# A change to a kernel

A Trainium2 kernel in raw Bass for eight cores. Each change is traced through the code before it is run; then its result is given, and at the end why.

## The inputs

From the reference program:

~~~python
kernel_name = 'mk_seq_postln_d1_jaxref_1024_6d8f92'
def setup_inputs(seed: int = 0):
    np.random.seed(seed)
    _w = jnp.asarray
    def _L0_attn_setup():
        import jax, jax.numpy as jnp
        import numpy as np
        import math
        B, S, DM, H = (4, 4096, 1024, 16)
        HD = DM // H
        key = jax.random.key(seed)
        ks = jax.random.split(key, 5)
        def xavier(k, shape):
            bound = math.sqrt(6.0 / (shape[0] + shape[1]))
            return jax.random.uniform(k, shape, jnp.float32, -bound, bound)
        return {'x': jax.random.normal(ks[0], (B, S, DM), jnp.float32), 'Wq': xavier(ks[1], (DM, DM)), 'Wk': xavier(ks[2], (DM, DM)), 'Wv': xavier(ks[3], (DM, DM)), 'Wfc': xavier(ks[4], (DM, DM))}
    _L0_attn_in = _L0_attn_setup()
    def _L0_ffn_setup():
        import jax, jax.numpy as jnp
        import numpy as np
        B, S, DIM = (4, 4096, 1024)
        BASE_COUPLING = 0.1
        NUM_CYCLES = 3
        def _gelu(x):
            return jax.nn.gelu(x, approximate=False)
        def _coupling_net(h, w1, b1, w2, b2, w3, b3, w4, b4):
            h = _gelu(h @ w1 + b1)
            h = _gelu(h @ w2 + b2)
            h = _gelu(h @ w3 + b3)
            return jax.nn.sigmoid(h @ w4 + b4)
        def _global_net(h, w1, b1, w2, b2, w3, b3):
            h = _gelu(h @ w1 + b1)
            h = _gelu(h @ w2 + b2)
            return jax.nn.sigmoid(h @ w3 + b3)
        def _twist(x):
            o_r, o_i, p_r, p_i = jnp.split(x, 4, axis=-1)
            return jnp.concatenate([p_r, -p_i, -o_r, o_i], axis=-1)
        key = jax.random.key(seed)
        ks = jax.random.split(key, 9)
        d = DIM
        def w(k, fan_in, fan_out):
            return jax.random.normal(k, (fan_in, fan_out), dtype=jnp.float32) / np.sqrt(fan_in).astype(np.float32)
        inp = {'x': jax.random.normal(ks[0], (B, S, d), dtype=jnp.float32)}
        cn_dims = [(d, d), (d, d // 2), (d // 2, d // 4), (d // 4, 1)]
        for i, (a, b) in enumerate(cn_dims):
            inp[f'cn_w{i + 1}'] = w(ks[1 + i], a, b)
            inp[f'cn_b{i + 1}'] = jnp.zeros((b,), dtype=jnp.float32)
        gc_dims = [(d, d // 2), (d // 2, d // 4), (d // 4, 1)]
        for i, (a, b) in enumerate(gc_dims):
            inp[f'gc_w{i + 1}'] = w(ks[5 + i], a, b)
            inp[f'gc_b{i + 1}'] = jnp.zeros((b,), dtype=jnp.float32)
        inp['adaptive_range'] = jnp.full((1,), 0.2, dtype=jnp.float32)
        return inp
    _L0_ffn_in = _L0_ffn_setup()
    _d = {
        "L0_attn_x": _L0_attn_in["x"],
        "L0_attn_Wq": _L0_attn_in["Wq"],
        "L0_attn_Wk": _L0_attn_in["Wk"],
        "L0_attn_Wv": _L0_attn_in["Wv"],
        "L0_attn_Wfc": _L0_attn_in["Wfc"],
        "L0_ffn_cn_w1": _L0_ffn_in["cn_w1"],
        "L0_ffn_cn_b1": _L0_ffn_in["cn_b1"],
        "L0_ffn_cn_w2": _L0_ffn_in["cn_w2"],
        "L0_ffn_cn_b2": _L0_ffn_in["cn_b2"],
        "L0_ffn_cn_w3": _L0_ffn_in["cn_w3"],
        "L0_ffn_cn_b3": _L0_ffn_in["cn_b3"],
        "L0_ffn_cn_w4": _L0_ffn_in["cn_w4"],
        "L0_ffn_cn_b4": _L0_ffn_in["cn_b4"],
        "L0_ffn_gc_w1": _L0_ffn_in["gc_w1"],
        "L0_ffn_gc_b1": _L0_ffn_in["gc_b1"],
        "L0_ffn_gc_w2": _L0_ffn_in["gc_w2"],
        "L0_ffn_gc_b2": _L0_ffn_in["gc_b2"],
        "L0_ffn_gc_w3": _L0_ffn_in["gc_w3"],
        "L0_ffn_gc_b3": _L0_ffn_in["gc_b3"],
        "L0_ffn_adaptive_range": _L0_ffn_in["adaptive_range"],
    }
    _x0 = _d["L0_attn_x"]
    _d["L0_attn_x"] = jax.random.normal(jax.random.fold_in(jax.random.key(seed), 1), (16, 2048, 1024), dtype=_x0.dtype)
    del _x0
    return _d
~~~

## The kernel

This version passes the check below. Parts that the changes do not touch are left out, as marked.

~~~python
import numpy as np
from contextlib import ExitStack
import concourse.bass as bass
import concourse.mybir as mybir
from concourse.bass_utils import run_bass_kernel_spmd
F32 = mybir.dt.float32
BF16 = mybir.dt.bfloat16
AF = mybir.ActivationFunctionType
ALU = mybir.AluOpType
AX = mybir.AxisListType
NCORES = 8
NTOK = 4096
D = 1024
NB = 8
NU = 128
NT = 32
LN_EPS = 1e-5
NEG = -1.0e30
LAG_S = 18
LAG_T = 19
LAG_FC = 23
LAG_X = 25
NSLOT = 151
QKV_ORD = {0: 0, 1: 1, 2: 2, 4: 3, 5: 4, 6: 5, 8: 6, 9: 7, 10: 8, 12: 9, 13: 10, 14: 11}
F_FIRST = {0: 2, 1: 1, 2: 1}
DENSE = []
SLOT_D = [[] for _ in range(NSLOT)]
IDX = {}
def add_dense(kind, a, c, slot=None):
    IDX[(kind, a, c)] = len(DENSE)
    if slot is not None:
        SLOT_D[slot].append(len(DENSE))
    DENSE.append((kind, a, c))
# ... lines 34 to 52 left out
N_ATT_DENSE = IDX[("Y", 1, 0)]
EVN, ADDN, BANK, PREV = [], [], [], []
# ... lines 55 to 62 left out
def build_nc():
    nc = bass.Bass("TRN2", target_bir_lowering=False)
    es = ExitStack()
    def din(name, shape):
        return nc.dram_tensor(name, shape, F32, kind="ExternalInput")
# ... lines 68 to 81 left out
    dout = nc.dram_tensor("out", [NTOK, D], F32, kind="ExternalOutput")
    sD_ = nc.dram_tensor("s_scr", [NT, 128, D], F32, kind="Internal")
    x1D = nc.dram_tensor("x1_scr", [NT, 128, D], BF16, kind="Internal")
    gD = nc.dram_tensor("g_scr", [NB, 1536], F32, kind="Internal")
    vD = nc.dram_tensor("v_scr", [2, 512, D], BF16, kind="Internal")
    BASE = (nc.sbuf_base + 63) // 64 * 64
    def at(name, cols, dtype, o):
        t = nc.alloc_sbuf_tensor_at(name, [128, cols], dtype, offset=BASE + o)
        assert BASE + o + cols * mybir.dt.size(dtype) <= nc.sbuf_top, name
        return t
# ... lines 92 to 98 left out
    QX = at("QX", 8192, BF16, 98304)
    KX = at("KX", 8192, BF16, 114688)
# ... lines 101 to 104 left out
    PT = [at("PT%d" % i, 512, BF16, 177408 + 1024 * i) for i in range(2)]
# ... lines 106 to 123 left out
    coef = [at("coef%d" % i, 20, F32, 29824 + 128 * i) for i in range(2)]
    ctmp = at("ctmp", 128, F32, 30080)
    yY = [at("Y0", 4096, F32, 147712), at("Y1", 4096, F32, 98304)]
    zZ = [at("Z0", 4096, F32, 81920), at("Z1", 4096, F32, 114688)]
    h1 = [at("h1%d" % i, 4096, BF16, 131072 + 8192 * i) for i in range(2)]
    h2 = at("h2", 2048, BF16, 164096)
    h3 = at("h3", 1024, BF16, 168192)
    th = at("th", 512, F32, 170240)
    tmp = [at("tmp%d" % i, 512, F32, 172288 + 2048 * i) for i in range(4)]
    tmv = [at("tmv%d" % i, 512, F32, o) for i, o in enumerate((205056, 207104, 30720))]
    G = [at("G%d" % i, 1536, F32, 49152 + 6144 * i) for i in range(2)]
    al2 = at("al2", 512, F32, 61440)
    be2 = at("be2", 512, F32, 63488)
    sL = [at("sL%d" % i, 1024, F32, 180480 + 4096 * i) for i in range(3)]
    oT = [at("oT%d" % i, 1024, F32, 192768 + 4096 * i) for i in range(3)]
    co = [209152]
    def col(name, cols, dtype):
        t = at(name, cols, dtype, co[0])
        co[0] += (cols * mybir.dt.size(dtype) + 31) // 32 * 32
        return t
    pk = col("pk_sb", 24, F32)
    st = col("st", NT * 12, F32)
# ... lines 146 to 156 left out
    def bank(name):
        return es.enter_context(nc.psum_tensor(name, [128, 512], F32))
    S = [bank("S0"), bank("S1")]
    TB = bank("T")
    AVB = bank("AV")
    XB = bank("X")
    DB = [bank("D0"), bank("D1"), bank("D2")]
# ... lines 164 to 167 left out
    def sem(name):
        return es.enter_context(nc.semaphore(name))
    def sems(name, k):
        return [sem(name + str(i)) for i in range(k)]
    sDN, sS, sT, sAV, sX, sL2, sL3, sL4, sGP = (
        sem(n) for n in ("sDN", "sS", "sT", "sAV", "sX", "sL2", "sL3", "sL4", "sGP"))
    sEXP, sEV, sPT, sAVe, sXe, sHA, sHB, sH2, sH3, sTH, sFA, sGA = (
        sem(n) for n in ("sEXP", "sEV", "sPT", "sAVe", "sXe", "sHA", "sHB", "sH2", "sH3",
                         "sTH", "sFA", "sGA"))
    sNM, sRC, sNORM, sAVo, sADD, sBN, sAG, sXB, sRED, sG, sM, sV, sA, sFN, sCO, sWN, sGC, sAB = (
        sem(n) for n in ("sNM", "sRC", "sNORM", "sAVo", "sADD", "sBN", "sAG", "sXB", "sRED",
                         "sG", "sM", "sV", "sA", "sFN", "sCO", "sWN", "sGC", "sAB"))
    sRS, sCF, sPAD = sem("sRS"), sem("sCF"), sem("sPAD")
    dXT, dWA, dQK, dVs, dVl = sems("dXT", 2), sems("dWA", 4), sems("dQK", 2), sems("dVs", 2), sems("dVl", 2)
    dXR, dSst, dX1, dX1L = sems("dXR", 2), sems("dSst", 2), sems("dX1", 2), sems("dX1L", 2)
    dSL, dO = sems("dSL", 3), sems("dO", 3)
    dMK, dID, dPK, dW1, dW2, dG, dGs = (sem(n) for n in ("dMK", "dID", "dPK", "dW1", "dW2", "dG", "dGs"))
    B1C, B2C, B3C, GB1, GB2 = 0, 8, 12, 15, 19
    def tensor_program(te):
        def scores(u):
            b, uu = divmod(u, 16)
# ... lines 189 to 201 left out
        def transposes(u):
            te.wait_ge(sNORM, u + 1)
            if u == 0:
                te.wait_ge(dID, 16)
            else:
                te.wait_ge(sPT, u)
            for g in range(4):
                mm = te.transpose(TBh[:, g * 128:(g + 1) * 128],
                                  Pn[u % 2][:, g * 128:(g + 1) * 128], ident[:, :])
            mm.then_inc(sT, 1)
        def weighted_sum(u):
# ... lines 213 to 218 left out
            if u >= 1:
                te.wait_ge(sAVe, u)
                te.wait_ge(sAVo, u)
            for g in range(4):
                mm = te.matmul(AVB[:, g * 128:(g + 1) * 128],
# ... lines 224 to 227 left out
        def x1_transposes(j):
            te.wait_ge(sXB, j + 1)
            if j >= 1:
                te.wait_ge(sXe, j)
            for k in range(8):
                mm = te.transpose(XBh[:, k * 128:(k + 1) * 128],
                                  x1b[j % 2][:, k * 128:(k + 1) * 128], ident[:, :])
            mm.then_inc(sX, 1)
        def dense(i):
            kind, a, c = DENSE[i]
            if PREV[i] is not None:
                te.wait_ge(sEV, EVN[PREV[i]])
                if ADDN[PREV[i]]:
                    te.wait_ge(sADD, ADDN[PREV[i]])
            if c == 0:
                if kind == "V":
                    te.wait_ge(dXT[a % 2], 16 * (a // 2 + 1))
                if kind in "VQK" and a == 0:
                    te.wait_ge(dWA["VQK".index(kind)], 16)
                if kind == "FC":
                    if a == 0:
                        te.wait_ge(dWA[3], 16)
                    te.wait_ge(sAVe, 4 * a + 4)
                    te.wait_ge(sAVo, 4 * a + 4)
                if kind == "Y":
                    te.wait_ge(dX1L[a % 2], 64 * (a // 2 + 1))
                    if a == 0:
                        te.wait_ge(dW1, 16)
                if kind == "Z" and a == 0:
                    te.wait_ge(sWN, 1)
            out = DB[BANK[i]][:, :]
            for k in range(8):
                if kind == "V":
                    l = xT[a % 2][:, k * 512 + (c // 2) * 128: k * 512 + (c // 2) * 128 + 128]
                    r = wv[:, k * 1024 + (c % 2) * 512: k * 1024 + (c % 2) * 512 + 512]
                elif kind == "FC":
                    l = attT[:, (a % 4) * 1024 + k * 128: (a % 4) * 1024 + k * 128 + 128]
                    r = wfc[:, k * 1024 + c * 512: k * 1024 + c * 512 + 512]
                else:
                    if kind == "Z" and k < 4:
                        l = w1n[:, k * 1024 + c * 128: k * 1024 + c * 128 + 128]
                    else:
                        w = {"Q": wq, "K": wk, "Y": w1, "Z": w1}[kind]
                        kk = k - 4 if kind == "Z" else k
                        l = w[:, kk * 1024 + c * 128: kk * 1024 + c * 128 + 128]
                    r = xT[a % 2][:, k * 512:(k + 1) * 512]
                mm = te.matmul(out, l, r, start=(k == 0), stop=(k == 7))
            mm.then_inc(sDN, 1)
        def layer2(q, ks):
            n, c = divmod(q, 3)
            if ks[0] == 0:
                if q == 0:
                    te.wait_ge(sEXP, NU)
                    te.wait_ge(sPT, NU)
                    te.wait_ge(sAVe, NU)
                    te.wait_ge(sAVo, NU)
                    te.wait_ge(dW2, 96)
                else:
                    te.wait_ge(sH2, 4 * q)
            if q == 1:
                te.wait_ge(sGA, 3)
            for k in ks:
                if c == 0:
                    te.wait_ge(sHA, 8 * n + k + 1)
                else:
                    te.wait_ge(sHB, 16 * n + 8 * (c - 1) + k + 1)
                for m in range(4):
                    mm = te.matmul(L2B[m][:, :], w2[:, k * 512 + m * 128: k * 512 + m * 128 + 128],
                                   h1[q % 2][:, k * 512:(k + 1) * 512],
                                   start=(k == 0), stop=(k == 7))
            if ks[-1] == 7:
                mm.then_inc(sL2, 1)
        def layer3(q):
            if q == 0:
                te.wait_ge(sXe, NT)
                te.wait_ge(sEV, EVN[N_ATT_DENSE - 1])
                te.wait_ge(sADD, 2 * NT)
            else:
                te.wait_ge(sTH, q)
            for k in range(4):
                te.wait_ge(sH2, 4 * q + k + 1)
                for m in range(2):
                    mm = te.matmul(L3B[m][:, :], w3[:, k * 256 + m * 128: k * 256 + m * 128 + 128],
                                   h2[:, k * 512:(k + 1) * 512], start=(k == 0), stop=(k == 3))
            mm.then_inc(sL3, 1)
        def layer4(q):
            te.wait_ge(sH3, 2 * q + 2)
            for k in range(2):
                mm = te.matmul(XB[:, :], w4[:, k * 128:(k + 1) * 128], h3[:, k * 512:(k + 1) * 512],
                               start=(k == 0), stop=(k == 1))
            mm.then_inc(sL4, 1)
        def global1():
            te.wait_ge(sGC, 1)
            te.wait_ge(sH2, 4)
            for m in range(4):
                for k in range(8):
                    mm = te.matmul(S[0][:, m * 2: m * 2 + 2], gw1[:, k * 512 + m * 128: k * 512 + m * 128 + 128],
                                   gc[:, k * 2: k * 2 + 2], start=(k == 0), stop=(k == 7))
            mm.then_inc(sGP, 1)
        def global2():
            te.wait_ge(sGA, 1)
            for m in range(2):
                for k in range(4):
                    mm = te.matmul(S[1][:, m * 2: m * 2 + 2], gw2[:, k * 256 + m * 128: k * 256 + m * 128 + 128],
                                   gh1[:, k * 2: k * 2 + 2], start=(k == 0), stop=(k == 3))
            mm.then_inc(sGP, 1)
        def global3():
            te.wait_ge(sGA, 2)
            for k in range(2):
                mm = te.matmul(TB[:, 0:2], gw3[:, k * 128:(k + 1) * 128], gh2[:, k * 2: k * 2 + 2],
                               start=(k == 0), stop=(k == 1))
            mm.then_inc(sGP, 1)
        for t in range(NSLOT):
# ... lines 341 to 352 left out
            if t == NSLOT - 3:
                dense(N_ATT_DENSE)
                layer2(0, range(8))
            if t >= LAG_X and (t - LAG_X) % 4 == 0 and (t - LAG_X) // 4 < NT:
                x1_transposes((t - LAG_X) // 4)
        for n in range(NB):
            q = 3 * n
            f = [IDX[("YZ"[i // 8], n + 1, i % 8)] for i in range(16)] if n + 1 < NB else []
            if n > 0:
                layer2(q, range(8))
                for i in f[0:1]:
                    dense(i)
                layer3(q)
                for i in f[1:2]:
                    dense(i)
                layer4(q)
                for i in f[2:4]:
                    dense(i)
                f = f[4:]
            else:
                dense(f[1])
                layer3(q)
                dense(f[2])
                global1()
                dense(f[3])
                global2()
                layer4(q)
                global3()
                dense(f[4])
                dense(f[5])
                f = f[6:]
            layer2(q + 1, range(0, 4))
            for i in f[0:1]:
                dense(i)
            layer2(q + 1, range(4, 8))
            for i in f[1:2]:
                dense(i)
            layer3(q + 1)
            for i in f[2:3]:
                dense(i)
            layer4(q + 1)
            gap = 4 if n > 0 else 2
            for i in f[3:3 + gap]:
                dense(i)
            f = f[3 + gap:]
            for j in range(4):
                layer2(q + 2, range(2 * j, 2 * j + 2))
                for i in f[j:j + 1]:
                    dense(i)
            for i in f[4:5]:
                dense(i)
            layer3(q + 2)
            layer4(q + 2)
    def scalar_program(a):
        def exps(u):
            a.wait_ge(sNM, u + 1)
            if u >= 3:
                a.wait_ge(sNORM, u - 2)
            for g in range(4):
                j = (u % 3) * 4 + g
                ins = a.activation(Pe[u % 3][:, g * 128:(g + 1) * 128], S[u % 2][:, g * 128:(g + 1) * 128],
                                   AF.Exp, bias=nm[:, j:j + 1], scale=1.0, accum_out=ls[:, j:j + 1])
            ins.then_inc(sEXP, 1)
        def evict(i):
            kind, b, c = DENSE[i]
            src = DB[BANK[i]][:, :]
            a.wait_ge(sDN, i + 1)
            if kind == "V":
                v = 4 * b + c // 2
                if v >= 2:
                    a.wait_ge(dVs[v % 2], 16 * (v // 2))
                a.activation(Vs[v % 2][:, (c % 2) * 512: (c % 2) * 512 + 512], src, AF.Copy).then_inc(sEV, 1)
            elif kind == "Q":
                if c == 0 and b >= 1:
                    a.wait_ge(dQK[1], 64 * b)
                a.activation(Qs[:, c * 512:(c + 1) * 512], src, AF.Copy, scale=0.125).then_inc(sEV, 1)
            elif kind == "K":
                a.activation(Ks[:, c * 512:(c + 1) * 512], src, AF.Copy).then_inc(sEV, 1)
            else:
                if b == 0 and kind == "Z":
                    a.wait_ge(dQK[1], 64 * NB)
                if b == 1:
                    a.wait_ge(sS, NU)
                if b >= 2:
                    a.wait_ge(sA, 16 * (b - 1))
                dst = (yY if kind == "Y" else zZ)[b % 2]
                a.activation(dst[:, c * 512:(c + 1) * 512], src, AF.Copy).then_inc(sEV, 1)
        def evict_pt(u):
            a.wait_ge(sT, u + 1)
            if u >= 2:
                a.wait_ge(sAV, u - 1)
            a.activation(PT[u % 2][:, :], TBh[:, 0:512], AF.Copy).then_inc(sPT, 1)
        def evict_even(u):
            j = u // 4
            a.wait_ge(sAV, u + 1)
            if u % 4 == 0 and j >= 4:
                a.wait_ge(sDN, IDX[("FC", j - 4, 1)] + 1)
            a.activation(bass.AP(attT, (j % 4) * 1024 + (u % 4) * 32, [[4096, 64], [8, 4], [128, 8], [1, 8]]),
                         bass.AP(AVB, 0, [[512, 64], [128, 4], [16, 8], [1, 8]]), AF.Copy).then_inc(sAVe, 1)
        def evict_x1(j):
            a.wait_ge(sX, j + 1)
            if j >= 2:
                a.wait_ge(sRED, j - 1)
                a.wait_ge(dX1[j % 2], 16 * (j // 2))
            a.activation(x1T[j % 2][:, :], XBh[:, :], AF.Copy).then_inc(sXe, 1)
        def gelu_first(n, k):
            q = 3 * n
            a.wait_ge(sEV, EVN[IDX[("Y", n, k)]])
            if q >= 2:
                a.wait_ge(sL2, q - 1)
            else:
                a.wait_ge(sAV, NU)
            a.activation(h1[q % 2][:, k * 512:(k + 1) * 512], yY[n % 2][:, k * 512:(k + 1) * 512],
                         AF.Gelu, bias=pk[:, B1C + k:B1C + k + 1]).then_inc(sHA, 1)
        def gelu_next(q, k):
            n, c = divmod(q, 3)
            u = 16 * n + 8 * (c - 1) + k
            a.wait_ge(sA, u + 1)
            if q >= 2:
                a.wait_ge(sL2, q - 1)
            a.activation(h1[q % 2][:, k * 512:(k + 1) * 512], tmp[k % 4][:, :],
                         AF.Gelu, bias=pk[:, B1C + k:B1C + k + 1]).then_inc(sHB, 1)
        def gelu2(q):
            a.wait_ge(sL2, q + 1)
            if q >= 1:
                a.wait_ge(sL3, q)
            for m in range(4):
                a.activation(h2[:, m * 512:(m + 1) * 512], L2B[m][:, :], AF.Gelu,
                             bias=pk[:, B2C + m:B2C + m + 1]).then_inc(sH2, 1)
        def gelu3(q):
            a.wait_ge(sL3, q + 1)
            if q >= 1:
                a.wait_ge(sL4, q)
            for m in range(2):
                a.activation(h3[:, m * 512:(m + 1) * 512], L3B[m][:, :], AF.Gelu,
                             bias=pk[:, B3C + m:B3C + m + 1]).then_inc(sH3, 1)
        def tanh(q):
            a.wait_ge(sL4, q + 1)
            if q >= 1:
                a.wait_ge(sG, q)
            if q == 0:
                a.wait_ge(sCO, 1)
            a.activation(th[:, :], XB[:, :], AF.Tanh, bias=cc[:, 0:1], scale=0.5).then_inc(sTH, 1)
        def final_a(j):
            n, i = divmod(j, 4)
            cf = coef[n % 2]
            a.wait_ge(sCF, n + 1)
            a.wait_ge(dSL[j % 3], 16 * (j // 3 + 1))
            if j >= 3:
                a.wait_ge(dO[j % 3], 32 * (j // 3))
            a.activation(oT[j % 3][:, 0:512], sL[j % 3][:, 0:512], AF.Identity,
                         bias=cf[:, 12 + i:13 + i], scale=cf[:, i:i + 1])
            a.activation(oT[j % 3][:, 512:1024], sL[j % 3][:, 512:1024], AF.Identity,
                         bias=cf[:, 16 + i:17 + i], scale=cf[:, i:i + 1]).then_inc(sFA, 1)
        def gelu_global(out, src, w, colbase):
            for m in range(w):
                ins = a.activation(out[:, m * 2:m * 2 + 2], src[:, m * 2:m * 2 + 2], AF.Gelu,
                                   bias=pk[:, colbase + m:colbase + m + 1])
            ins.then_inc(sGA, 1)
        for t in range(NSLOT):
# ... lines 513 to 527 left out
                    gelu_first(0, k)
            if t == NSLOT - 3:
                evict(N_ATT_DENSE)
            if t >= LAG_X and (t - LAG_X) % 4 == 0 and (t - LAG_X) // 4 < NT:
                evict_x1((t - LAG_X) // 4)
        for n in range(NB):
            q = 3 * n
            f = [IDX[("YZ"[i // 8], n + 1, i % 8)] for i in range(16)] if n + 1 < NB else []
            prev = [4 * (n - 1) + i for i in range(4)] if n > 0 else []
            gelu2(q)
            if n > 0:
                for i in f[0:1]:
                    evict(i)
                gelu3(q)
                for i in f[1:2]:
                    evict(i)
                tanh(q)
                for i in f[2:3]:
                    evict(i)
                gelu_next(q + 1, 0)
                for i in f[3:4]:
                    evict(i)
                f = f[4:]
            else:
                evict(f[1])
                gelu3(q)
                evict(f[2])
                a.wait_ge(sGP, 1)
                gelu_global(gh1, S[0], 4, GB1)
                evict(f[3])
                a.wait_ge(sGP, 2)
                gelu_global(gh2, S[1], 2, GB2)
                tanh(q)
                a.wait_ge(sGP, 3)
                a.activation(gth[:, :], TB[:, 0:2], AF.Tanh, bias=cc[:, 1:2], scale=0.5).then_inc(sGA, 1)
                evict(f[4])
                gelu_next(q + 1, 0)
                evict(f[5])
                f = f[6:]
            for k in range(1, 6):
                gelu_next(q + 1, k)
            for i in f[0:1]:
                evict(i)
            gelu_next(q + 1, 6)
            gelu_next(q + 1, 7)
            gelu2(q + 1)
            for j in prev[0:1]:
                final_a(j)
            for i in f[1:2]:
                evict(i)
            gelu3(q + 1)
            for i in f[2:3]:
                evict(i)
            tanh(q + 1)
            gap = 4 if n > 0 else 2
            g, f = f[3:3 + gap], f[3 + gap:]
            for j in prev[1:2]:
                final_a(j)
            for i in g[0:1]:
                evict(i)
            for j in prev[2:3]:
                final_a(j)
            for i in g[1:-1]:
                evict(i)
            gelu_next(q + 2, 0)
            gelu_next(q + 2, 1)
            if gap > 1:
                for i in g[-1:]:
                    evict(i)
            for k in range(2, 8):
                if n + 1 < NB and k % 2 == 0:
                    gelu_first(n + 1, k // 2 - 1)
                gelu_next(q + 2, k)
                if k % 2 == 1:
                    for i in f[k // 2 - 1: k // 2]:
                        evict(i)
            for i in f[3:4]:
                evict(i)
            gelu2(q + 2)
            for i in f[4:5]:
                evict(i)
            for j in prev[3:4]:
                final_a(j)
            gelu3(q + 2)
            tanh(q + 2)
            if n + 1 < NB:
                for k in range(3, 8):
                    gelu_first(n + 1, k)
        for i in range(4):
            final_a(4 * (NB - 1) + i)
    def vector_program(v):
        def negmax(u):
            v.wait_ge(sS, u + 1)
            if u >= 3:
                v.wait_ge(sEXP, u - 2)
            j = (u % 3) * 4
            v.tensor_reduce(nm[:, j:j + 4], S[u % 2][:, :].rearrange("p (g t) -> p g t", g=4),
                            AX.X, ALU.max, negate=True).then_inc(sNM, 1)
        def normalise(u):
            j = (u % 3) * 4
            v.wait_ge(sEXP, u + 1)
            v.reciprocal(rl[:, j:j + 4], ls[:, j:j + 4]).then_inc(sRC, 1)
            v.wait_ge(sRC, u + 1)
            if u >= 2:
                v.wait_ge(sT, u - 1)
            v.tensor_tensor(Pn[u % 2][:, :].rearrange("p (g t) -> p g t", g=4),
                            Pe[u % 3][:, :].rearrange("p (g t) -> p g t", g=4),
                            bass.AP(rl, j, [[12, 128], [1, 4], [0, 128]]), ALU.mult).then_inc(sNORM, 1)
        def evict_odd(u):
            j = u // 4
            v.wait_ge(sAVe, u + 1)
            if u % 4 == 0 and j >= 4:
                v.wait_ge(sDN, IDX[("FC", j - 4, 1)] + 1)
            v.tensor_copy(bass.AP(attT, 64 * 4096 + (j % 4) * 1024 + (u % 4) * 32,
                                  [[4096, 64], [8, 4], [128, 8], [1, 8]]),
                          bass.AP(AVB, 8, [[512, 64], [128, 4], [16, 8], [1, 8]])).then_inc(sAVo, 1)
        def residual(i):
            _, j, h = DENSE[i]
            v.wait_ge(sDN, i + 1)
            if h == 0:
                v.wait_ge(dXR[j % 2], 16 * (j // 2 + 1))
                if j >= 2:
                    v.wait_ge(dSst[j % 2], 16 * (j // 2))
            v.tensor_tensor(sT_[j % 2][:, h * 512:(h + 1) * 512], DB[BANK[i]][:, :],
                            xr[j % 2][:, h * 512:(h + 1) * 512], ALU.add).then_inc(sADD, 1)
        def statistics(j):
            for h in range(2):
                v.wait_ge(sADD, 2 * j + 1 + h)
                v.bn_stats(st[:, j * 12 + h * 6: j * 12 + h * 6 + 6],
                           sT_[j % 2][:, h * 512:(h + 1) * 512]).then_inc(sBN, 1)
            v.wait_ge(sBN, 2 * j + 2)
            v.bn_aggr(ag[:, j * 2:j * 2 + 2], st[:, j * 12:j * 12 + 12]).then_inc(sAG, 1)
        def x1_bf(j):
            v.wait_ge(sRS, j + 1)
            if j >= 2:
                v.wait_ge(sX, j - 1)
            v.tensor_scalar(x1b[j % 2][:, :], sT_[j % 2][:, :], ag[:, j * 2:j * 2 + 1], rs[:, j:j + 1],
                            ALU.subtract, ALU.mult).then_inc(sXB, 1)
        def token_sum(j):
            v.wait_ge(sXe, j + 1)
            v.tensor_reduce(red[:, j * 8:j * 8 + 8], x1T[j % 2][:, :].rearrange("p (k t) -> p k t", k=8),
                            AX.X, ALU.add).then_inc(sRED, 1)
        def coupling(q):
            n, c = divmod(q, 3)
            v.wait_ge(sTH, q + 1)
            if n >= 2 and c == 0:
                v.wait_ge(dGs, 16 * (n - 1))
            v.tensor_scalar(G[n % 2][:, c * 512:(c + 1) * 512], th[:, :], cc[:, 3:4],
                            cc[:, 4 + n // 4:5 + n // 4], ALU.mult, ALU.add).then_inc(sG, 1)
        def cycle_two(n):
            g1 = G[n % 2][:, 0:512]
            y, z = yY[n % 2], zZ[n % 2]
            u0 = 16 * n
            v.wait_ge(sG, 3 * n + 1)
            v.wait_ge(sEV, EVN[IDX[("Z", n, 7)]])
            for k in range(9):
                if k < 8:
                    if u0 + k >= 4:
                        v.wait_ge(sHB, u0 + k - 3)
                    v.tensor_tensor(tmp[k % 4][:, :], z[:, k * 512:(k + 1) * 512], g1, ALU.mult).then_inc(sM, 1)
                if k >= 1:
                    v.wait_ge(sM, 16 * n + k)
                    v.tensor_tensor(tmp[(k - 1) % 4][:, :], tmp[(k - 1) % 4][:, :],
                                    y[:, (k - 1) * 512:k * 512], ALU.add).then_inc(sA, 1)
        def cycle_three(n):
            g1, g2 = G[n % 2][:, 0:512], G[n % 2][:, 512:1024]
            y, z = yY[n % 2], zZ[n % 2]
            u0 = 16 * n + 8
            v.wait_ge(sG, 3 * n + 2)
            v.scalar_tensor_tensor(al2[:, :], g1, -1.0, g2, ALU.mult, ALU.mult).then_inc(sAB, 1)
            v.tensor_tensor(be2[:, :], g1, g2, ALU.add).then_inc(sAB, 1)
            v.wait_ge(sAB, 3 * n + 1)
            v.tensor_scalar(al2[:, :], al2[:, :], 1.0, None, ALU.add).then_inc(sAB, 1)
            for k in range(9):
                if k < 8:
                    v.wait_ge(sHB, u0 + k - 3)
                    if k == 0:
                        v.wait_ge(sAB, 3 * n + 2)
                    if k >= 3:
                        v.wait_ge(sA, u0 + k - 2)
                    elif n >= 1:
                        v.wait_ge(sA, 16 * n)
                    v.tensor_tensor(tmv[k % 3][:, :], z[:, k * 512:(k + 1) * 512], be2[:, :],
                                    ALU.mult).then_inc(sV, 1)
                    if k == 0:
                        v.wait_ge(sAB, 3 * n + 3)
                    v.tensor_tensor(tmp[k % 4][:, :], y[:, k * 512:(k + 1) * 512], al2[:, :],
                                    ALU.mult).then_inc(sM, 1)
                if k >= 1:
                    v.wait_ge(sM, 16 * n + 8 + k)
                    v.wait_ge(sV, 8 * n + k)
                    v.tensor_tensor(tmp[(k - 1) % 4][:, :], tmp[(k - 1) % 4][:, :],
                                    tmv[(k - 1) % 3][:, :], ALU.add).then_inc(sA, 1)
        def final_v(j):
            n, i = divmod(j, 4)
            cf = coef[n % 2]
            v.wait_ge(sFA, j + 1)
            o, s = oT[j % 3], sL[j % 3]
            v.scalar_tensor_tensor(o[:, 0:512], s[:, 512:1024], cf[:, 4 + i:5 + i], o[:, 0:512],
                                   ALU.mult, ALU.add)
            v.scalar_tensor_tensor(o[:, 512:1024], s[:, 0:512], cf[:, 8 + i:9 + i], o[:, 512:1024],
                                   ALU.mult, ALU.add).then_inc(sFN, 1)
        v.wait_ge(dPK, 16)
        v.tensor_scalar(cc[:, 0:1], pk[:, 14:15], 0.5, None, ALU.mult)
        v.tensor_scalar(cc[:, 1:2], pk[:, 21:22], 0.5, None, ALU.mult)
        v.tensor_scalar(cc[:, 2:3], pk[:, 22:23], 0.7, None, ALU.mult)
        v.tensor_scalar(cc[:, 3:4], pk[:, 22:23], 0.3, None, ALU.mult).then_inc(sCO, 1)
        for t in range(NSLOT):
            u, ut = t - LAG_S, t - LAG_T
# ... lines 737 to 755 left out
            if t == 126:
                v.wait_ge(dW1, 16)
                v.wait_ge(sDN, IDX[("Q", NB - 1, 7)] + 1)
                v.tensor_scalar(w1n[:, :], w1[:, 4096:8192], -1.0, None, ALU.mult).then_inc(sWN, 1)
        v.wait_ge(sRED, NT)
        v.tensor_reduce(gsum[:, :], bass.AP(red, 0, [[NT * 8, 128], [128, 2], [1, 8], [8, 16]]),
                        AX.X, ALU.add).then_inc(sRED, 1)
        v.wait_ge(sRED, NT + 1)
        v.tensor_scalar(bass.AP(gc, 0, [[16, 128], [1, 2], [2, 8]]),
                        bass.AP(gsum, 0, [[16, 128], [8, 2], [1, 8]]),
                        1.0 / 2048.0, None, ALU.mult).then_inc(sGC, 1)
        v.wait_ge(sGA, 3)
        v.wait_ge(sCO, 1)
        v.tensor_scalar(cc[:, 4:6], gth[:, :], cc[:, 2:3], 0.1, ALU.mult, ALU.add).then_inc(sCO, 1)
        v.wait_ge(sCO, 2)
        for n in range(NB):
            prev = [4 * (n - 1) + i for i in range(4)] if n > 0 else []
            coupling(3 * n)
            cycle_two(n)
            for j in prev[0:1]:
                final_v(j)
            coupling(3 * n + 1)
            cycle_three(n)
            for j in prev[1:4]:
                final_v(j)
            coupling(3 * n + 2)
        for i in range(4):
            final_v(4 * (NB - 1) + i)
    def gpsimd_program(g):
        def load_x(b):
            if b >= 2:
                g.wait_ge(sDN, IDX[("K", b - 2, 7)] + 1)
            g.dma_start(xT[b % 2][:, :], dxT.ap()[b]).then_inc(dXT[b % 2], 16)
        def rstd(j):
            g.wait_ge(sAG, j + 1)
            g.tensor_scalar(vt[:, 0:1], ag[:, j * 2 + 1:j * 2 + 2], LN_EPS, None, ALU.add)
            g.drain()
            g.tensor_tensor(rs[:, j:j + 1], vt[:, 0:1], mhalf[:, 0:1], ALU.pow).then_inc(sRS, 1)
        def coefficients(n):
# ... lines 795 to 797 left out
            def w(i):
                return ctmp[:, 4 * i:4 * i + 4]
            def stc(o):
                return bass.AP(st, 48 * n + o, [[NT * 12, 128], [12, 4]])
            def agc(o):
                return bass.AP(ag, 8 * n + o, [[NT * 2, 128], [2, 4]])
            g.wait_ge(sAG, 4 * n + 4)
            g.tensor_tensor(w(0), stc(7), stc(10), ALU.add)
            g.tensor_tensor(w(1), stc(1), stc(4), ALU.add)
# ... lines 807 to 844 left out
            if n >= 2:
                g.wait_ge(sFN, 4 * (n - 1))
            g.tensor_tensor(cf[:, 0:4], w(14), w(24), ALU.mult)
            g.tensor_tensor(cf[:, 4:8], w(13), w(24), ALU.mult)
# ... lines 849 to 858 left out
            g.drain()
            g.tensor_scalar(cf[:, 12:16], w(30), -1.0, None, ALU.mult).then_inc(sCF, 1)
        load_x(0)
        g.dma_start(wv[:, :], dwv.ap()).then_inc(dWA[0], 16)
# ... lines 863 to 873 left out
        for t in range(NSLOT):
            if t % 16 == 0 and 2 <= t // 16 + 1 < NB:
                load_x(t // 16 + 1)
            if t == 118:
                g.wait_ge(sDN, IDX[("V", NB - 1, 7)] + 1)
                g.dma_start(w1[:, :], dw1.ap()).then_inc(dW1, 16)
            if t == 127:
                g.wait_ge(sDN, IDX[("K", NB - 1, 7)] + 1)
                g.dma_start(w2[:, :], dw2.ap()).then_inc(dW2, 16)
                g.dma_start(w3[:, :], dw3.ap()).then_inc(dW2, 16)
# ... lines 884 to 892 left out
    def sync_program(s):
        def load_xr(j):
            if j >= 2:
                s.wait_ge(sADD, 2 * j - 2)
            s.dma_start(xr[j % 2][:, :], dxr.ap()[j * 128:(j + 1) * 128, :]).then_inc(dXR[j % 2], 16)
        def store_v(v):
            b, tt = divmod(v, 4)
            s.wait_ge(sEV, EVN[IDX[("V", b, 2 * tt + 1)]])
            if b >= 2 and tt == 0:
                s.wait_ge(dVl[b % 2], 256 * (b // 2))
            row = (b % 2) * 512 + (tt % 2) * 256 + (tt // 2) * 32
            s.dma_start(bass.AP(vD, row * D, [[64 * D, 4], [D, 32], [1, D]]), Vs[v % 2][:, :]
                        ).then_inc(dVs[v % 2], 16)
        def gather_v(b):
            s.wait_ge(dVs[0], 32 * (b + 1))
            s.wait_ge(dVs[1], 32 * (b + 1))
            if b >= 2:
                s.wait_ge(sAV, 16 * (b - 1))
            for h in range(16):
                s.dma_start(bass.AP(V2[b % 2], h * 8 * 4160, [[4160, 8], [64, 64], [1, 64]]),
                            bass.AP(vD, (b % 2) * 512 * D + h * 64, [[64 * D, 8], [D, 64], [1, 64]])
                            ).then_inc(dVl[b % 2], 16)
        def shuffle(src, dst, b, half):
            for par in range(2):
                s.dma_start(bass.AP(dst, half * 4096 + par * 256, [[8192, 64], [512, 8], [1, 256]]),
                            bass.AP(src, par * 64 * 4096 + half * 256, [[4096, 64], [512, 8], [1, 256]])
                            ).then_inc(dQK[half], 16)
        def load_x1(n):
            b = IDX[("Z", n - 2, 7)] if n >= 2 else IDX[("K", 6 + n, 7)]
            s.wait_ge(sDN, b + 1)
            s.wait_ge(dX1[0], 32 * (n + 1))
            s.wait_ge(dX1[1], 32 * (n + 1))
            for i in range(4):
                s.dma_start(bass.AP(xT[n % 2], i * 128, [[4096, 128], [512, 8], [1, 128]]),
                            bass.AP(x1D, (4 * n + i) * 128 * D, [[D, 128], [128, 8], [1, 128]])
                            ).then_inc(dX1L[n % 2], 16)
        def load_s(j):
            if j >= 3:
                s.wait_ge(sFN, j - 2)
            else:
                s.wait_ge(sXB, NT)
                s.wait_ge(dSst[0], 16 * (NT // 2))
                s.wait_ge(dSst[1], 16 * (NT // 2))
            s.dma_start(sL[j % 3][:, :], sD_.ap()[j]).then_inc(dSL[j % 3], 16)
        def store_out(j):
            s.wait_ge(sFN, j + 1)
            s.dma_start(dout.ap()[j * 128:(j + 1) * 128, 768:1024], oT[j % 3][:, 0:256]).then_inc(dO[j % 3], 16)
            s.dma_start(dout.ap()[j * 128:(j + 1) * 128, 0:768], oT[j % 3][:, 256:1024]).then_inc(dO[j % 3], 16)
        def gather_g(n):
            s.wait_ge(sG, 3 * n + 3)
            if n >= 2:
                s.wait_ge(sCF, n - 1)
            s.dma_start(gD.ap()[n:n + 1, :], G[n % 2][0:1, :]).then_inc(dGs, 16)
            s.wait_ge(dGs, 16 * (n + 1))
            s.dma_start(gcol[n % 2][:, :], bass.AP(gD, n * 1536, [[1, 128], [128, 12]]),
                        allow_slow_non_contiguous=True).then_inc(dG, 16)
        s.dma_start(pk[:, :], dpk.ap()).then_inc(dPK, 16)
        load_xr(0)
        load_xr(1)
        for t in range(NSLOT):
# ... lines 953 to 970 left out
            if jf >= 0 and jf % 4 == 0 and jf // 4 < NT:
                j = jf // 4
                s.wait_ge(sADD, 2 * j + 2)
                s.dma_start(sD_.ap()[j], sT_[j % 2][:, :]).then_inc(dSst[j % 2], 16)
                if j + 2 < NT:
# ... lines 976 to 1012 left out
        def _(te):
            tensor_program(te)
        @block.scalar
        def _(a):
            scalar_program(a)
        @block.vector
        def _(v):
            vector_program(v)
        @block.gpsimd
        def _(g):
            gpsimd_program(g)
        @block.sync
        def _(s):
            sync_program(s)
    es.close()
    return nc
PERM = np.concatenate([np.arange(768, 1024), np.arange(0, 768)])
def kernel(**inputs):
    def f(name):
        return np.asarray(inputs[name], dtype=np.float32)
    def kmajor(w):
        k, n = w.shape
        return np.ascontiguousarray(w.reshape(k // 128, 128, n).transpose(1, 0, 2).reshape(128, -1))
    x = f("L0_attn_x")
    assert x.shape == (16, 2048, 1024)
    pk = np.zeros((128, 24), np.float32)
# ... lines 1039 to 1074 left out
~~~

## The check

Each version is built for the chip and then run in the instruction-level simulator with its race detector on. The run must end, and the outputs must be finite and agree with the reference within bounds. A version can fail by a data race, a semaphore race, a deadlock, NaN or inf, wrong values, a read of memory that it has not written, or a refusal by the build. The simulator fills memory that was never written with NaN and refuses most reads of bytes that still belong to an earlier tile.

## Change 1, to the kernel above

~~~diff
--- before.py
+++ after.py
@@ -130,10 +130,10 @@
     h3 = at("h3", 1024, BF16, 168192)
     th = at("th", 512, F32, 170240)
     tmp = [at("tmp%d" % i, 512, F32, 172288 + 2048 * i) for i in range(4)]
-    tmv = [at("tmv%d" % i, 512, F32, o) for i, o in enumerate((205056, 207104, 30720))]
+    tmv = [at("tmv%d" % i, 512, F32, o) for i, o in enumerate((207104, 30720))]
+    A1 = [at("A1%d" % i, 512, F32, o) for i, o in enumerate(
+        (18944, 20992, 23040, 25088, 27136, 61440, 63488, 205056))]
     G = [at("G%d" % i, 1536, F32, 49152 + 6144 * i) for i in range(2)]
-    al2 = at("al2", 512, F32, 61440)
-    be2 = at("be2", 512, F32, 63488)
     sL = [at("sL%d" % i, 1024, F32, 180480 + 4096 * i) for i in range(3)]
     oT = [at("oT%d" % i, 1024, F32, 192768 + 4096 * i) for i in range(3)]
     co = [209152]
@@ -174,9 +174,9 @@
     sEXP, sEV, sPT, sAVe, sXe, sHA, sHB, sH2, sH3, sTH, sFA, sGA = (
         sem(n) for n in ("sEXP", "sEV", "sPT", "sAVe", "sXe", "sHA", "sHB", "sH2", "sH3",
                          "sTH", "sFA", "sGA"))
-    sNM, sRC, sNORM, sAVo, sADD, sBN, sAG, sXB, sRED, sG, sM, sV, sA, sFN, sCO, sWN, sGC, sAB = (
+    sNM, sRC, sNORM, sAVo, sADD, sBN, sAG, sXB, sRED, sG, sM, sV, sA, sFN, sCO, sWN, sGC, sMB, sB = (
         sem(n) for n in ("sNM", "sRC", "sNORM", "sAVo", "sADD", "sBN", "sAG", "sXB", "sRED",
-                         "sG", "sM", "sV", "sA", "sFN", "sCO", "sWN", "sGC", "sAB"))
+                         "sG", "sM", "sV", "sA", "sFN", "sCO", "sWN", "sGC", "sMB", "sB"))
     sRS, sCF, sPAD = sem("sRS"), sem("sCF"), sem("sPAD")
     dXT, dWA, dQK, dVs, dVl = sems("dXT", 2), sems("dWA", 4), sems("dQK", 2), sems("dVs", 2), sems("dVl", 2)
     dXR, dSst, dX1, dX1L = sems("dXR", 2), sems("dSst", 2), sems("dX1", 2), sems("dX1L", 2)
@@ -359,7 +359,6 @@
             q = 3 * n
             f = [IDX[("YZ"[i // 8], n + 1, i % 8)] for i in range(16)] if n + 1 < NB else []
             if n > 0:
-                layer2(q, range(8))
                 for i in f[0:1]:
                     dense(i)
                 layer3(q)
@@ -381,28 +380,43 @@
                 dense(f[4])
                 dense(f[5])
                 f = f[6:]
-            layer2(q + 1, range(0, 4))
+            layer2(q + 1, range(0, 2))
             for i in f[0:1]:
                 dense(i)
-            layer2(q + 1, range(4, 8))
+            layer2(q + 1, range(2, 5))
             for i in f[1:2]:
                 dense(i)
-            layer3(q + 1)
+            layer2(q + 1, range(5, 8))
             for i in f[2:3]:
                 dense(i)
+            layer3(q + 1)
+            for i in f[3:4]:
+                dense(i)
             layer4(q + 1)
-            gap = 4 if n > 0 else 2
-            for i in f[3:3 + gap]:
+            for i in f[4:6]:
                 dense(i)
-            f = f[3 + gap:]
-            for j in range(4):
+            f = f[6:]
+            for j in range(3):
                 layer2(q + 2, range(2 * j, 2 * j + 2))
                 for i in f[j:j + 1]:
                     dense(i)
-            for i in f[4:5]:
-                dense(i)
+            if n > 0:
+                layer2(q + 2, range(6, 7))
+                for i in f[3:4]:
+                    dense(i)
+                layer2(q + 2, range(7, 8))
+                for i in f[4:5]:
+                    dense(i)
+            else:
+                layer2(q + 2, range(6, 8))
+                dense(f[3])
             layer3(q + 2)
+            if n + 1 < NB:
+                layer2(q + 3, range(8))
             layer4(q + 2)
+            if n > 0:
+                for i in f[5:6]:
+                    dense(i)
     def scalar_program(a):
         def exps(u):
             a.wait_ge(sNM, u + 1)
@@ -470,8 +484,8 @@
             a.wait_ge(sA, u + 1)
             if q >= 2:
                 a.wait_ge(sL2, q - 1)
-            a.activation(h1[q % 2][:, k * 512:(k + 1) * 512], tmp[k % 4][:, :],
-                         AF.Gelu, bias=pk[:, B1C + k:B1C + k + 1]).then_inc(sHB, 1)
+            src = A1[k] if c == 1 else tmp[k % 4]
+            a.activation(h1[q % 2][:, k * 512:(k + 1) * 512], src[:, :], AF.Gelu, bias=pk[:, B1C + k:B1C + k + 1]).then_inc(sHB, 1)
         def gelu2(q):
             a.wait_ge(sL2, q + 1)
             if q >= 1:
@@ -534,7 +548,7 @@
             q = 3 * n
             f = [IDX[("YZ"[i // 8], n + 1, i % 8)] for i in range(16)] if n + 1 < NB else []
             prev = [4 * (n - 1) + i for i in range(4)] if n > 0 else []
-            gelu2(q)
+            more = n + 1 < NB
             if n > 0:
                 for i in f[0:1]:
                     evict(i)
@@ -542,13 +556,9 @@
                 for i in f[1:2]:
                     evict(i)
                 tanh(q)
-                for i in f[2:3]:
-                    evict(i)
-                gelu_next(q + 1, 0)
-                for i in f[3:4]:
-                    evict(i)
-                f = f[4:]
+                f = f[2:]
             else:
+                gelu2(q)
                 evict(f[1])
                 gelu3(q)
                 evict(f[2])
@@ -560,59 +570,82 @@
                 tanh(q)
                 a.wait_ge(sGP, 3)
                 a.activation(gth[:, :], TB[:, 0:2], AF.Tanh, bias=cc[:, 1:2], scale=0.5).then_inc(sGA, 1)
-                evict(f[4])
-                gelu_next(q + 1, 0)
-                evict(f[5])
-                f = f[6:]
-            for k in range(1, 6):
-                gelu_next(q + 1, k)
+                f = f[4:]
+            if more:
+                gelu_first(n + 1, 0)
+                gelu_first(n + 1, 1)
+            gelu_next(q + 1, 0)
             for i in f[0:1]:
+                evict(i)
+            gelu_next(q + 1, 1)
+            for i in f[1:2]:
+                evict(i)
+            gelu_next(q + 1, 2)
+            gelu_next(q + 1, 3)
+            for i in f[2:3]:
+                evict(i)
+            gelu_next(q + 1, 4)
+            gelu_next(q + 1, 5)
+            for i in f[3:4]:
                 evict(i)
             gelu_next(q + 1, 6)
             gelu_next(q + 1, 7)
             gelu2(q + 1)
-            for j in prev[0:1]:
+            for i in f[4:5]:
+                evict(i)
+            gelu3(q + 1)
+            for i in f[5:6]:
+                evict(i)
+            tanh(q + 1)
+            if more:
+                gelu_first(n + 1, 2)
+                gelu_first(n + 1, 3)
+            for i in f[6:7]:
+                evict(i)
+            gelu_next(q + 2, 0)
+            for i in f[7:8]:
+                evict(i)
+            f = f[8:]
+            gelu_next(q + 2, 1)
+            if more:
+                gelu_first(n + 1, 4)
+            gelu_next(q + 2, 2)
+            if more:
+                gelu_first(n + 1, 5)
+            for i in f[0:1]:
+                evict(i)
+            gelu_next(q + 2, 3)
+            if more:
+                gelu_first(n + 1, 6)
+            gelu_next(q + 2, 4)
+            if more:
+                gelu_first(n + 1, 7)
+            for i in f[1:2]:
+                evict(i)
+            gelu_next(q + 2, 5)
+            for i in f[2:3]:
+                evict(i)
+            gelu_next(q + 2, 6)
+            if n > 0:
+                for i in f[3:4]:
+                    evict(i)
+                f = f[4:]
+            else:
+                f = f[3:]
+            gelu_next(q + 2, 7)
+            gelu2(q + 2)
+            for i in f[0:1]:
+                evict(i)
+            gelu3(q + 2)
+            for j in prev[0:3]:
+                final_a(j)
+            if more:
+                gelu2(q + 3)
+            tanh(q + 2)
+            for j in prev[3:4]:
                 final_a(j)
             for i in f[1:2]:
                 evict(i)
-            gelu3(q + 1)
-            for i in f[2:3]:
-                evict(i)
-            tanh(q + 1)
-            gap = 4 if n > 0 else 2
-            g, f = f[3:3 + gap], f[3 + gap:]
-            for j in prev[1:2]:
-                final_a(j)
-            for i in g[0:1]:
-                evict(i)
-            for j in prev[2:3]:
-                final_a(j)
-            for i in g[1:-1]:
-                evict(i)
-            gelu_next(q + 2, 0)
-            gelu_next(q + 2, 1)
-            if gap > 1:
-                for i in g[-1:]:
-                    evict(i)
-            for k in range(2, 8):
-                if n + 1 < NB and k % 2 == 0:
-                    gelu_first(n + 1, k // 2 - 1)
-                gelu_next(q + 2, k)
-                if k % 2 == 1:
-                    for i in f[k // 2 - 1: k // 2]:
-                        evict(i)
-            for i in f[3:4]:
-                evict(i)
-            gelu2(q + 2)
-            for i in f[4:5]:
-                evict(i)
-            for j in prev[3:4]:
-                final_a(j)
-            gelu3(q + 2)
-            tanh(q + 2)
-            if n + 1 < NB:
-                for k in range(3, 8):
-                    gelu_first(n + 1, k)
         for i in range(4):
             final_a(4 * (NB - 1) + i)
     def vector_program(v):
@@ -677,47 +710,51 @@
         def cycle_two(n):
             g1 = G[n % 2][:, 0:512]
             y, z = yY[n % 2], zZ[n % 2]
-            u0 = 16 * n
             v.wait_ge(sG, 3 * n + 1)
             v.wait_ge(sEV, EVN[IDX[("Z", n, 7)]])
+            if n >= 1:
+                v.wait_ge(sHB, 16 * n)
             for k in range(9):
                 if k < 8:
-                    if u0 + k >= 4:
-                        v.wait_ge(sHB, u0 + k - 3)
+                    if k >= 4:
+                        v.wait_ge(sA, 16 * n + k - 3)
                     v.tensor_tensor(tmp[k % 4][:, :], z[:, k * 512:(k + 1) * 512], g1, ALU.mult).then_inc(sM, 1)
                 if k >= 1:
                     v.wait_ge(sM, 16 * n + k)
-                    v.tensor_tensor(tmp[(k - 1) % 4][:, :], tmp[(k - 1) % 4][:, :],
+                    v.tensor_tensor(A1[k - 1][:, :], tmp[(k - 1) % 4][:, :],
                                     y[:, (k - 1) * 512:k * 512], ALU.add).then_inc(sA, 1)
+        def second_product(n, ks):
+            g1 = G[n % 2][:, 0:512]
+            y, z = yY[n % 2], zZ[n % 2]
+            for k in list(ks) + [ks[-1] + 1]:
+                if k in ks:
+                    if 8 * n + k >= 2:
+                        v.wait_ge(sB, 8 * n + k - 1)
+                    v.tensor_tensor(tmv[k % 2][:, :], y[:, k * 512:(k + 1) * 512], g1, ALU.mult).then_inc(sMB, 1)
+                if k - 1 in ks:
+                    v.wait_ge(sMB, 8 * n + k)
+                    v.wait_ge(sM, 16 * n + 8)
+                    v.tensor_tensor(z[:, (k - 1) * 512:k * 512], z[:, (k - 1) * 512:k * 512],
+                                    tmv[(k - 1) % 2][:, :], ALU.subtract).then_inc(sB, 1)
         def cycle_three(n):
-            g1, g2 = G[n % 2][:, 0:512], G[n % 2][:, 512:1024]
-            y, z = yY[n % 2], zZ[n % 2]
+            g2 = G[n % 2][:, 512:1024]
+            z = zZ[n % 2]
             u0 = 16 * n + 8
             v.wait_ge(sG, 3 * n + 2)
-            v.scalar_tensor_tensor(al2[:, :], g1, -1.0, g2, ALU.mult, ALU.mult).then_inc(sAB, 1)
-            v.tensor_tensor(be2[:, :], g1, g2, ALU.add).then_inc(sAB, 1)
-            v.wait_ge(sAB, 3 * n + 1)
-            v.tensor_scalar(al2[:, :], al2[:, :], 1.0, None, ALU.add).then_inc(sAB, 1)
             for k in range(9):
                 if k < 8:
-                    v.wait_ge(sHB, u0 + k - 3)
-                    if k == 0:
-                        v.wait_ge(sAB, 3 * n + 2)
-                    if k >= 3:
-                        v.wait_ge(sA, u0 + k - 2)
-                    elif n >= 1:
-                        v.wait_ge(sA, 16 * n)
-                    v.tensor_tensor(tmv[k % 3][:, :], z[:, k * 512:(k + 1) * 512], be2[:, :],
-                                    ALU.mult).then_inc(sV, 1)
-                    if k == 0:
-                        v.wait_ge(sAB, 3 * n + 3)
-                    v.tensor_tensor(tmp[k % 4][:, :], y[:, k * 512:(k + 1) * 512], al2[:, :],
-                                    ALU.mult).then_inc(sM, 1)
+                    if k < 4:
+                        v.wait_ge(sA, u0)
+                    else:
+                        v.wait_ge(sHB, u0 + k - 3)
+                    v.wait_ge(sB, 8 * n + k + 1)
+                    v.tensor_tensor(tmp[k % 4][:, :], z[:, k * 512:(k + 1) * 512], g2, ALU.mult).then_inc(sM, 1)
                 if k >= 1:
-                    v.wait_ge(sM, 16 * n + 8 + k)
-                    v.wait_ge(sV, 8 * n + k)
+                    v.wait_ge(sM, u0 + k)
                     v.tensor_tensor(tmp[(k - 1) % 4][:, :], tmp[(k - 1) % 4][:, :],
-                                    tmv[(k - 1) % 3][:, :], ALU.add).then_inc(sA, 1)
+                                    A1[k - 1][:, :], ALU.add).then_inc(sA, 1)
+                if 1 <= k <= 3:
+                    second_product(n, [4 + k])
         def final_v(j):
             n, i = divmod(j, 4)
             cf = coef[n % 2]
@@ -772,13 +809,14 @@
             prev = [4 * (n - 1) + i for i in range(4)] if n > 0 else []
             coupling(3 * n)
             cycle_two(n)
-            for j in prev[0:1]:
-                final_v(j)
+            second_product(n, [0, 1, 2, 3, 4])
             coupling(3 * n + 1)
             cycle_three(n)
-            for j in prev[1:4]:
+            for j in prev[0:3]:
                 final_v(j)
             coupling(3 * n + 2)
+            for j in prev[3:4]:
+                final_v(j)
         for i in range(4):
             final_v(4 * (NB - 1) + i)
     def gpsimd_program(g):
~~~

### Trace

1. The diff, hunk by hunk.
- Buffers: `tmv` goes from three to two (207104, 30720). `A1`, eight F32 [128,512] tiles, is new. `al2` and `be2` go; 61440, 63488 and 205056 become A1[5], A1[6] and A1[7].
- Semaphores: `sAB` goes, `sMB` and `sB` come.
- Tensor loop: `layer2(q)` at the top for n > 0 goes; `layer2(q + 3, range(8))` now stands between layer3(q+2) and layer4(q+2). Denses are regrouped.
- `gelu_next`: reads `A1[k]` when c == 1.
- Scalar loop: evictions are regrouped, `gelu2(q + 3)` precedes tanh(q+2), and `gelu_first(n + 1, 0)` and `(n + 1, 1)` now precede `gelu_next(q + 1, 0)`.
- Vector: `cycle_two` writes A1, `second_product` rewrites `z` in place, `cycle_three` uses z, g2 and A1.
- Vector loop: second_product(n, 0..4) is added and the final_v calls move.

2. Dense and eviction orders. For n = 0, f[0] is `N_ATT_DENSE`, issued earlier. The tensor queue runs f1, f2, f3, f4, f5, then f6, f7, f8, f9, f10, f11, then f12, f13, f14 and f15. The scalar queue runs f1, f2, f3, `f = f[4:]`, then f4 to f11, `f = f[8:]`, f12 to f14, `f = f[3:]`, f15. Both cover 1 to 15 in order. For n = 1 the tensor queue runs f0 to f3, f4 to f9, f10 to f14, f15; the scalar queue runs f0, f1, f2 to f9, f10 to f13, f14, f15. Order and counts agree. At n = 7, f is empty on both sides.

3. New tensor order of layer2(q+3). At n = 0 this is layer2(3): it waits `sH2 >= 12`, which gelu2(2) supplies, and `sHA >= 8 + k + 1` from gelu_first(1, k). gelu2(3) waits `sL2 >= 4` and `sL3 >= 3`; layer3(2) precedes layer2(3) on the tensor queue, and gelu3(2) does not wait on layer2(3). layer4(2) needs `sH3 >= 6` from gelu3(2), issued ahead of gelu2(3). The tail has no cycle of its own.

4. The moved gelu_first calls. Are their waits met from work already issued? The function is unchanged:
`q = 3 * n`, `a.wait_ge(sEV, EVN[IDX[("Y", n, k)]])`, `if q >= 2: a.wait_ge(sL2, q - 1)`, then a write of `h1[q % 2]`.
At outer n = 0 the call is gelu_first(1, 0). Inside it q = 3, so the wait is `sL2 >= 2` and the target is h1[1]. The sEV part is met: f0 is evicted at `t == NSLOT - 3`, f1 in the n = 0 block.

5. Who raises sL2? Only `if ks[-1] == 7: mm.then_inc(sL2, 1)` in layer2. layer2(0), issued at `NSLOT - 3`, makes it 1. The second increment is the one at the end of layer2(1), after the piece `layer2(q + 1, range(5, 8))`. Every other layer2 call stands later on the tensor queue.

6. What does layer2(1) need? There n, c = divmod(1, 3) = (0, 1). It waits `sH2 >= 4` (gelu2(0)), `sGA >= 3` (the gth activation), and for k = 0 `te.wait_ge(sHB, 16 * n + 8 * (c - 1) + k + 1)`, which is sHB >= 1. sHB is raised only by gelu_next. The first such call in the scalar program is `gelu_next(q + 1, 0)`, that is gelu_next(1, 0), directly after gelu_first(1, 0) and gelu_first(1, 1).

7. Can the scalar engine pass over the waiting gelu_first? The Trainium skill (PSUM page, engine versus sequencer instructions) states that the ScalarE queue is strict FIFO, and the wait stands in that same instruction stream. So gelu_next(1, 0) cannot start before gelu_first(1, 0). The chain is:
gelu_first(1, 0) waits for sL2 = 2; that needs layer2(1) to complete; that needs sHB = 1; that needs gelu_next(1, 0), behind gelu_first(1, 0). The cycle is closed. Before the change, gelu_first(n+1, 0) stood after gelu_next(q+2, 1), where layer2(1) already had all eight of its sHB inputs, so the same wait could be met.

8. Is the wait merely conservative, or could another buffer separate the two? h1 is still two tiles, `for i in range(2)`. gelu_first(1, 0) writes h1[3 % 2] = h1[1] and gelu_next(1, 0) writes h1[1 % 2] = h1[1], the same bytes. The wait guards a real reuse, and nothing in the diff alters it.

9. Does the run reach that point? In the scalar n = 0 block, gelu2(0) waits on layer2(0), gelu3(0) on layer3(0), the global activations on sGP 1 to 3, tanh(0) on layer4(0). These follow the tensor order layer3(0), global1, global2, layer4(0), global3, unchanged. The removed evict(f[4]) feeds nothing before global3: f4 and f5 come after it on the tensor queue. The scalar engine therefore gets to gelu_first(1, 0), unless something fails earlier.

10. Could vector work fail first? cycle_two(0) starts after `sG >= 1`. Products 0 to 3 go into tmp[0..3]; product k >= 4 waits `sA >= k - 3`, so product 4 waits for the add that read tmp[0]. Add k-1 waits `sM >= k` and writes A1[k-1]. Each slot's last reader is awaited.
second_product(0): k = 2 waits `sB >= 1` before refilling tmv[0]; each subtract waits `sMB >= k` and `sM >= 8`, so z is rewritten only after all eight products read it. These close. coupling(1) then waits `sTH >= 2`, which tanh(1) never supplies, so the vector engine joins the stall.

11. Addresses. A1[5], A1[6] and A1[7] take the old al2, be2 and tmv[0] bytes. A1[0..4] span 18944 to 29184, ending below coef at 29824. The other tiles around 18944 are in left-out lines, so an overlap there cannot be judged. All A1 tiles read in gelu_next(1, k) are written by cycle_two(0), guarded by `sA >= k + 1`.

12. Weighing. The order counts, the tail order and the new vector chain close. The cycle in steps 4 to 7 holds on every schedule, in the first FFN block, with printed lines on each side. The one rival is an unseen overlap under A1[0..4], which no printed line shows. The forecast is a hang, with the scalar engine at `sL2 >= 2` and the tensor engine unable to finish layer2(1).

Verdict before the run: it deadlocks (chance of passing: 2 in 100).

### Result

The version deadlocked.

~~~text
DeadlockException: Deadlock detected!
simulate(): machine quiescent with 5 timeline(s) still parked — deadlock:
  Core 0: ACT waits for PE, PE waits for ACT.
  Core 0: ACT is stuck at I-10196 (EventSemaphore, just before kernel.py:479): sL2 (Sem105) is 1 and must be >= 2. PE I-5772 (Matmult, kernel.py:295) would add 1, but comes 61 instructions after I-5711, where PE is stuck; 22 more instructions would add to it.
  Core 0: PE is stuck at I-5711 (EventSemaphore, just before kernel.py:295): sHB (Sem115) is 0 and must be >= 1. ACT I-10202 (Activation, kernel.py:488) would add 1, but comes 6 instructions after I-10196, where ACT is stuck; 127 more instructions would add to it.
  Core 0: PL is stuck at I-14596 (EventSemaphore, just before kernel.py:852): dG (Sem174) is 0 and must be >= 16. SP I-15565 (DMACopy, kernel.py:985) would add 16, but comes 3 instructions after I-15562, where SP is stuck; 7 more instructions would add to it.
  Core 0: SP is stuck at I-15562 (EventSemaphore, just before kernel.py:983): sG (Sem130) is 1 and must be >= 3. DVE I-13436 (TensorScalarPtr, kernel.py:708) would add 1, but comes 1 instruction after I-13435, where DVE is stuck; 22 more instructions would add to it.
  Core 0: DVE is stuck at I-13435 (EventSemaphore, just before kernel.py:708): sTH (Sem118) is 1 and must be >= 2. ACT I-10247 (Activation, kernel.py:509) would add 1, but comes 51 instructions after I-10196, where ACT is stuck; 22 more instructions would add to it.
~~~

## Trying a fix

Steps 4 to 8 found this fault. ACT is parked where `gelu_first(1, 0)` needs sL2 >= 2 (it is 1); PE is parked in `layer2(1)` with sHB 0, needing 1 from ACT's later `gelu_next(1, 0)`. The other three only follow. A repair must place both moved calls after `gelu_next(q + 1, 7)`.

~~~diff
--- before.py
+++ after.py
@@ -572,7 +572,4 @@
                 a.activation(gth[:, :], TB[:, 0:2], AF.Tanh, bias=cc[:, 1:2], scale=0.5).then_inc(sGA, 1)
                 f = f[4:]
-            if more:
-                gelu_first(n + 1, 0)
-                gelu_first(n + 1, 1)
             gelu_next(q + 1, 0)
             for i in f[0:1]:
@@ -599,4 +596,6 @@
             tanh(q + 1)
             if more:
+                gelu_first(n + 1, 0)
+                gelu_first(n + 1, 1)
                 gelu_first(n + 1, 2)
                 gelu_first(n + 1, 3)
~~~

After `tanh(q + 1)` every input of `layer2(q + 1)` is issued, and `gelu2(q + 1)` has already awaited sL2 >= q + 2, so the reuse wait is met. All eight `gelu_first` calls still precede `gelu2(q + 3)`, and the eviction order is untouched. The later interleaving closes even if each dense waits for the preceding eviction. The remaining risks are the left-out sync order and the unseen tiles under A1[0] to A1[4], which the hang could have hidden. Chance of passing: 82 in 100.

The patched version passed the check.

The run confirms that the build ends with correct values in the simulator; it was not run on a chip. The patch cures the cycle and keeps the sL2 guard. It gives up the first two gelus' place ahead of `gelu_next(q + 1, 0)`. "A repair must place both moved calls after" holds only while `h1` keeps two tiles, `for i in range(2)`.

## Why change 1 failed

The deciding rule comes from the code's waits and the Trainium skill's PSUM page, which makes ScalarE's queue strict FIFO: a wait is met only by work that needs nothing behind it. Before the change these lines were protected by standing after `gelu_next(q + 2, 1)`. A chip would hang too (not run): the waits are real instructions, and the skill's hang page lists unsatisfiable semaphore waits as a cause.

The trace in hindsight. Steps 4 to 7 decided it, and they hold. Step 10's remark that coupling(1) stalls is also confirmed. Step 11 left open whether A1[0..4], 18944 to 29184, overlaps tiles in left-out lines. The patched version keeps those addresses and passes, so the check found no fault there. The same pass supports steps 2, 3 and 10 on the dense order, the moved layer2(q+3) and the in-place rewrite of z, as far as the simulator goes.

To carry over. When a change moves a wait earlier on an in-order engine, trace its semaphore to the instruction that brings it to the awaited count, and check that neither this instruction nor anything that it depends on, on any engine, needs work issued behind the wait on the same engine.
